# A change to a kernel

A Trainium2 kernel in Tile. Each change is traced through the code before it is run; then its result is given, and at the end why.

## The kernel

This version passes the check below.

~~~python
from contextlib import ExitStack
import concourse.bass as bass
import concourse.tile as tile
from concourse import mybir
from concourse._compat import with_exitstack
from concourse.masks import make_identity
F32 = mybir.dt.float32
BF16 = mybir.dt.bfloat16
F16 = mybir.dt.float16
I32 = mybir.dt.int32
AF = mybir.ActivationFunctionType
OP = mybir.AluOpType
AX = mybir.AxisListType
P = 128
ALPHA = 0.2
EPS = 1e-5
TILES = 35
GT = 5
PITCH = 36
CHUNK = 12
RUN = 64
KC = 4
def bcast(ap, parts=P):
    return bass.AP(tensor=ap.tensor, offset=ap.offset, ap=[[0, parts], *[list(x) for x in ap.ap]])
@with_exitstack
def kernel_body(ctx: ExitStack, tc: tile.TileContext, x, src, dst, w_heads, b_heads, a_heads,
                        g_heads, beta_heads, w_out, b_out, a_out, g_out, beta_out, router, w1, b1, w2, b2,
                        out):
    nc = tc.nc
    N, F = x.shape
    E = src.shape[0]
    H, D = b_heads.shape
    HD = H * D
    R1 = HD + H
    R2 = F + 1
    NE = w1.shape[0]
    KF = F // P
    KH = HD // P
    NB = -(-N // P)
    LAST = N - (NB - 1) * P
    EP = P - 1
    W = CHUNK * KC
    SEGS = -(-E // (EP * W))
    EC = SEGS * W
    REST = E - (EP - 1) * EC
    assert 3 * W <= REST <= EC
    CAP = TILES * P
    PIT = PITCH * P
    SLOTS = NB * PIT + E + RUN
    assert 2 * NB <= P and RUN <= (PITCH - TILES) * P
    CB = 7
    assert NB % CB == 0
    tiles = [TILES] * NB
    mean_tiles = (E - N) * LAST // N + LAST
    tiles[NB - 1] = min(TILES, -(-(mean_tiles + 256) // (P * GT)) * GT)
    RBL = 3
    NCH = -(-NB // RBL)
    ZROW = NB * P
    dram = ctx.enter_context(tc.tile_pool(name="dram", bufs=1, space=bass.MemoryType.DRAM))
    srt = dram.tile([2 * SLOTS, 1], F16, name="srt")
    srow = dram.tile([NB * PIT], BF16, name="srow")
    tab1 = dram.tile([NB * P + 1, R1], F32, name="tab1")
    ssrc1 = dram.tile([NB * P, H], F32, name="ssrc1")
    tab2 = dram.tile([NB * P + 1, R2], F32, name="tab2")
    const = ctx.enter_context(tc.tile_pool(name="const", bufs=1))
    banks = {}
    def psum_of(stage, es, **bufs):
        assert sum(bufs.values()) <= 8
        banks["pool"] = es.enter_context(tc.tile_pool(name=f"psum_{stage}", bufs=1, space=bass.MemoryType.PSUM))
        banks["bufs"] = bufs
    def bank(tag, name):
        return banks["pool"].tile([P, 512], F32, tag=tag, name=name, bufs=banks["bufs"][tag])
    ident = const.tile([P, P], F32, name="ident")
    make_identity(nc, ident)
    iota_n = const.tile([P, P], F32, name="iota_n")
    nc.gpsimd.iota(iota_n, pattern=[[1, P]], base=0, channel_multiplier=0, allow_small_or_imprecise_dtypes=True)
    iota_p = const.tile([P, 1], F32, name="iota_p")
    nc.gpsimd.iota(iota_p, pattern=[[0, 1]], base=0, channel_multiplier=1, allow_small_or_imprecise_dtypes=True)
    iota_e = const.tile([P, NE], F32, name="iota_e")
    nc.gpsimd.iota(iota_e, pattern=[[1, NE]], base=0, channel_multiplier=0, allow_small_or_imprecise_dtypes=True)
    zero = const.tile([1, R1], F32, name="zero")
    nc.vector.memset(zero, 0.0)
    nc.sync.dma_start(tab1[ZROW:, :], zero)
    nc.sync.dma_start(tab2[ZROW:, :], zero[:, :R2])
    dst_idx = [const.tile([P, RBL * PITCH], I32, name=f"dst_idx{c}") for c in range(NCH)]
    sloc = [const.tile([P, RBL * PITCH], F32, name=f"sloc{c}") for c in range(NCH)]
    over_i = const.tile([1, 1], I32, name="over_i")
    good = const.tile([P, 1], F32, name="good")
    s1 = const.tile([P, NB, H], F32, name="s1")
    s2 = const.tile([P, NB, 1], F32, name="s2")
    sel1 = const.tile([P, NB, 3, H], BF16, name="sel1")
    sel2 = const.tile([P, NB, 3, 1], BF16, name="sel2")
    def pieces(pool, to, of, k):
        left = pool.tile([P, NB, k], F32, name=f"left{k}")
        nc.vector.tensor_copy(to[:, :, 0, :], of)
        nc.vector.tensor_sub(left, of, to[:, :, 0, :])
        nc.vector.tensor_copy(to[:, :, 1, :], left)
        nc.vector.tensor_sub(left, left, to[:, :, 1, :])
        nc.vector.tensor_copy(to[:, :, 2, :], left)
    mid = ctx.enter_context(tc.tile_pool(name="mid_c", bufs=1))
    C2 = F + 2
    sort = ExitStack()
    psum_of("sort", sort, up=1, pos=1, run=1, pt=1, ph=2, pk=2)
    sp = sort.enter_context(tc.tile_pool(name="sort", bufs=1))
    sw = sort.enter_context(tc.tile_pool(name="sort_w", bufs=2))
    src_i = sp.tile([EP, EC], I32, name="src_i")
    dst_i = sp.tile([EP, EC], I32, name="dst_i")
    dig = sp.tile([EP, EC], F16, name="dig")
    kept = sp.tile([EP, 2, EC], F16, name="kept")
    tmp = sp.tile([EP, EC], I32, name="tmp")
    tmp2 = sp.tile([EP, EC], I32, name="tmp2")
    def load_edges(engine, to, of, lo, hi):
        rows = of[:(EP - 1) * EC].rearrange("(p c) -> p c", c=EC)
        for r0, r1 in ((0, P - 16), (P - 16, EP - 1)):
            engine.dma_start(to[r0:r1, lo:hi], rows[r0:r1, lo:hi])
        hi = min(hi, REST)
        engine.dma_start(to[EP - 1:, lo:hi], of[(EP - 1) * EC + lo:(EP - 1) * EC + hi].rearrange("(p c) -> p c", p=1))
    def blocks_of(lo, hi):
        nc.vector.tensor_single_scalar(tmp[:, lo:hi], src_i[:, lo:hi], 7, op=OP.logical_shift_right)
        nc.scalar.copy(dig[:, lo:hi], tmp[:, lo:hi])
    def numbers_kept():
        nc.vector.tensor_scalar(tmp, src_i, P - 1, 3, op0=OP.bitwise_and, op1=OP.logical_shift_left)
        nc.vector.tensor_single_scalar(tmp2, dst_i, 10, op=OP.logical_shift_right)
        nc.vector.scalar_tensor_tensor(kept[:, 0, :], tmp, 8.0, tmp2, op0=OP.add, op1=OP.add)
        nc.vector.tensor_single_scalar(tmp, dst_i, 1023, op=OP.bitwise_and)
        nc.scalar.copy(kept[:, 1, :], tmp)
    block_no = sp.tile([EP, NB, KC], F16, name="block_no")
    place_no = sp.tile([EP, RUN, KC], F16, name="place_no")
    before = sp.tile([P, P], F16, name="before")
    eye = sp.tile([P, P], F16, name="eye")
    ones = sp.tile([P, P], F32, name="ones")
    none = sp.tile([P, NB * PITCH], F16, name="none")
    whats = [sp.tile([EP, CHUNK, P, KC], F16, name=f"what{i}") for i in range(2)]
    B2 = 2 * NB
    start = sp.tile([P, 1], F32, name="start")
    count = sp.tile([P, SEGS * KC], F16, name="count")
    end = sp.tile([P, 1 + SEGS * KC], F32, name="end")
    left = sp.tile([EP, EC], F16, name="left")
    seg = [{} for _ in range(SEGS)]
    def by_column(of, g):
        return of[:, g * W:(g + 1) * W].rearrange("p (j k) -> p j k", k=KC)
    def over(of, n):
        return of[:, :, None, :].to_broadcast([EP, CHUNK, n, KC])
    def each(of, n):
        return of[:, None, :, :].to_broadcast([EP, CHUNK, n, KC])
    def lefts(g0, g1):
        cols = slice(g0 * W, g1 * W)
        digs = dig[:, cols].rearrange("p (s j k) -> p s j k", j=CHUNK, k=KC)
        to = left[:, cols].rearrange("p (s j k) -> p s j k", j=CHUNK, k=KC)
        nc.vector.memset(left[:, cols], 0.0)
        for d in range(1, CHUNK):
            same = sw.tile([EP, 10, CHUNK - 1, KC], F16, name="same")[:, :g1 - g0, d - 1:, :]
            nc.vector.tensor_tensor(same, digs[:, :, d:, :], digs[:, :, :CHUNK - d, :], op=OP.is_equal)
            nc.vector.tensor_add(to[:, :, d:, :], to[:, :, d:, :], same)
    def rows_of_blocks(g):
        here = seg[g]["here"] = sw.tile([EP, CHUNK, NB, KC], F16, name="here", bufs=5)
        nc.vector.tensor_tensor(here, over(by_column(dig, g), NB), each(block_no, NB), op=OP.is_equal)
    def counts_before(g):
        here = seg[g]["here"]
        up_ps = bank("up", "up_ps")
        for j in range(CHUNK):
            nc.tensor.matmul(up_ps[:, :NB * KC], before[:EP, :], here[:, j].rearrange("p b k -> p (b k)"),
                             start=(j == 0), stop=(j == CHUNK - 1))
        up = seg[g]["up"] = sw.tile([P, NB, KC], F16, name="up", bufs=3)
        nc.scalar.copy(up.rearrange("p b k -> p (b k)"), up_ps[:, :NB * KC])
        for i in range(2):
            nc.sync.dma_start(count[i * NB:(i + 1) * NB, g * KC:(g + 1) * KC], up[EP:, :, :])
    def places_before(g):
        mine = seg[g]["mine"] = sw.tile([EP, CHUNK, NB, KC], F16, name="mine", bufs=3)
        nc.vector.tensor_mul(mine, seg[g]["here"], each(seg[g]["up"][:EP], NB))
    def places(g):
        mine = seg[g]["mine"]
        pos = seg[g]["pos"] = bank("pos", "pos")
        for b in range(NB):
            nc.tensor.matmul(pos[:, :W], eye[:EP, :], mine[:, :, b, :], start=(b == 0), stop=(b == NB - 1))
    def both_sides(g):
        place = sw.tile([EP, W], F16, name="place")
        nc.vector.tensor_add(place, seg[g]["pos"][:EP, :W], left[:, g * W:(g + 1) * W])
        slot = seg[g]["slot"] = sw.tile([EP, CHUNK, RUN, KC], F16, name="slot")
        nc.vector.tensor_tensor(slot, over(place.rearrange("p (j k) -> p j k", k=KC), RUN), each(place_no, RUN),
                                op=OP.is_equal)
        for i in range(2):
            nc.vector.tensor_mul(whats[g % 2][:, :, i * NB:(i + 1) * NB, :], seg[g]["here"],
                                 over(by_column(kept[:, i], g), NB))
        c0 = g * KC
        nc.vector.tensor_tensor_scan(end[:B2, 1 + c0:1 + c0 + KC], count[:B2, c0:c0 + KC], count[:B2, c0:c0 + KC],
                                     initial=end[:B2, c0:c0 + 1], op0=OP.add, op1=OP.max)
        to = seg[g]["to"] = sw.tile([P, KC], I32, name="to")
        nc.vector.tensor_copy(to[:B2], end[:B2, c0:c0 + KC])
    def append(g):
        run_ps = bank("run", "run_ps")
        for k in range(KC):
            for j in range(CHUNK):
                nc.tensor.matmul(run_ps[:, k * RUN:(k + 1) * RUN], whats[g % 2][:, j, :, k], seg[g]["slot"][:, j, :, k],
                                 start=(j == 0), stop=(j == CHUNK - 1))
        run = sw.tile([P, KC, RUN], F16, name="run", bufs=3)
        nc.scalar.copy(run[:B2].rearrange("p k r -> p (k r)"), run_ps[:B2, :KC * RUN])
        for k in range(KC):
            nc.gpsimd.indirect_dma_start(
                out=srt, out_offset=bass.IndirectOffsetOnAxis(ap=seg[g]["to"][:B2, k:k + 1], axis=0),
                in_=run[:B2, k, :], in_offset=None)
        seg[g] = None
    C1 = HD + 2 * H
    wt = sp.tile([P, KF, C1], F32, name="wt")
    bias = sp.tile([P, C1], F32, name="bias")
    a_s = [sp.tile([P, H, D], F32, name=f"a_{i}") for i in range(2)]
    chunks = {}
    blocks = {}
    def feature_weights():
        pr = sp.tile([P, H, D], F32, name="pr")
        for i in range(2):
            to = slice(HD + i * H, HD + (i + 1) * H)
            for of in [wt[:, k, :] for k in range(KF)] + [bias]:
                nc.vector.tensor_mul(pr, of[:, :HD].rearrange("p (h d) -> p h d", h=H), a_s[i])
                nc.vector.tensor_reduce(of[:, to], pr, axis=AX.X, op=OP.add)
    def load_x(c):
        xc = sw.tile([P, CB, F], F32, name="xc", bufs=3)
        c0 = c * CB
        full = min(CB, N // P - c0)
        if full < CB:
            nc.vector.memset(xc[:, full, :], 0.0)
            nc.sync.dma_start(xc[:LAST, full, :], x[(NB - 1) * P:, :])
        nc.sync.dma_start(xc[:, :full, :], x[c0 * P:(c0 + full) * P, :].rearrange("(b p) f -> p b f", p=P))
        chunks[c] = {"x": xc}
    def spread(c):
        st = sw.tile([P, CB, nc.vector.BN_STATS_DIM], F32, name="st")
        mv = chunks[c]["mv"] = sw.tile([P, CB, 2], F32, name="mv")
        for i in range(CB):
            nc.vector.bn_stats(st[:, i, :], chunks[c]["x"][:, i, :])
            nc.vector.bn_aggr(mv[:, i, :], st[:, i, :])
        rstd = chunks[c]["rstd"] = sw.tile([P, CB], F32, name="rstd")
        nc.vector.tensor_scalar_add(rstd, mv[:, :, 1], EPS)
        nc.scalar.activation(rstd, rstd, AF.Sqrt)
    def scales(c):
        rstd = chunks[c]["rstd"]
        nc.vector.reciprocal(rstd, rstd)
        shift = chunks[c]["shift"] = sw.tile([P, CB], F32, name="shift")
        nc.vector.scalar_tensor_tensor(shift, chunks[c]["mv"][:, :, 0], -1.0, rstd, op0=OP.mult, op1=OP.mult)
    def normed_x(b):
        c, i = chunks[b // CB], b % CB
        xn = blocks[b] = sw.tile([P, F], F32, name="xn", bufs=3)
        nc.scalar.activation(xn, c["x"][:, i, :], AF.Identity, scale=c["rstd"][:, i:i + 1], bias=c["shift"][:, i:i + 1])
    def turned_x(b):
        pt = bank("pt", "pt")
        for k in range(KF):
            nc.tensor.transpose(pt[:, k * P:(k + 1) * P], blocks[b][:, k * P:(k + 1) * P], ident)
        blocks[b] = pt
    def turned_copy(b):
        xt = sw.tile([P, KF, P], F32, name="xt", bufs=3)
        nc.scalar.copy(xt.rearrange("p k n -> p (k n)"), blocks[b][:, :F])
        blocks[b] = xt
    def products(b):
        ph = bank("ph", "ph")
        pk = bank("pk", "pk")
        for to, cols in ((ph, slice(0, HD)), (pk[:, :2 * H], slice(HD, C1))):
            for k in range(KF):
                nc.tensor.matmul(to, blocks[b][:, k, :], wt[:, k, cols], start=(k == 0), stop=(k == KF - 1))
        blocks[b] = ph, pk
    def table_rows(b):
        ph, pk = blocks.pop(b)
        row = sw.tile([P, C1], F32, name="row", bufs=3)
        nc.vector.tensor_add(row[:, HD:], pk[:, :2 * H], bias[:, HD:])
        nc.vector.tensor_add(row[:, :HD], ph, bias[:, :HD])
        nc.scalar.copy(s1[:, b, :], row[:, R1:])
        nc.sync.dma_start(tab1[b * P:(b + 1) * P, :], row[:, :R1])
    def tick(n):
        for stage, behind in ((table_rows, 4), (products, 3), (turned_copy, 2), (turned_x, 1), (normed_x, 0)):
            if 0 <= n - behind < NB:
                stage(n - behind)
        if (n + 3) % CB == 0 and n + 3 < NB:
            spread((n + 3) // CB)
        if (n + 1) % CB == 0 and n + 1 < NB:
            scales((n + 1) // CB)
            if (n + 1) // CB + 2 < NB // CB:
                load_x((n + 1) // CB + 2)
    gam = mid.tile([P, KH], F32, name="gam")
    bet = mid.tile([P, KH], F32, name="bet")
    wo = mid.tile([P, KH, C2], F32, name="wo")
    bo = mid.tile([P, C2], F32, name="bo")
    ao = sp.tile([P, 2, F], F32, name="ao")
    ones_m = sp.tile([P, P], F32, name="ones_m")
    def load_middle():
        with nc.allow_non_contiguous_dma(reason="a column of 128 features"):
            nc.sync.dma_start(gam, g_heads.rearrange("h d -> (h d)").rearrange("(k p) -> p k", p=P))
            nc.sync.dma_start(bet, beta_heads.rearrange("h d -> (h d)").rearrange("(k p) -> p k", p=P))
        nc.sync.dma_start(wo[:, :, :F], w_out.rearrange("(k p) n -> p k n", p=P))
        nc.sync.dma_start(bo[:, :F], bcast(b_out))
        nc.sync.dma_start(ao, bcast(a_out.rearrange("(s f) -> s f", s=2)))
    def middle_weights():
        pr = sp.tile([P, F], F32, name="pr_m")
        for i in range(2):
            for of in [wo[:, k, :] for k in range(KH)] + [bo]:
                nc.vector.scalar_tensor_tensor(pr, of[:, :F], 1.0, ao[:, 1 - i, :], op0=OP.mult, op1=OP.mult,
                                               accum_out=of[:, F + i:F + i + 1])
        pw = bank("ph", "pw")
        for k in range(KH):
            nc.tensor.matmul(pw[:, :C2], ones_m, wo[:, k, :], start=(k == 0), stop=(k == KH - 1))
        nc.vector.tensor_sub(bo, bo, pw[:, :C2])
    with tc.manual_schedule():
        load_edges(nc.sync, src_i, src, 0, 3 * W)
        nc.vector.memset(src_i[:, REST:], NB * P)
        nc.vector.memset(dst_i[:, REST:], 0)
        load_edges(nc.sync, src_i, src, 3 * W, EC)
        load_edges(nc.scalar, dst_i, dst, 0, EC)
        nc.scalar.dma_start(wt[:, :, :HD], w_heads.rearrange("(k p) n -> p k n", p=P))
        nc.scalar.dma_start(bias[:, :HD], bcast(b_heads.rearrange("h d -> (h d)")))
        for i, part in enumerate((a_heads[:, D:], a_heads[:, :D])):
            nc.scalar.dma_start(a_s[i], bcast(part))
        for c in range(2):
            load_x(c)
        nc.gpsimd.iota(block_no, pattern=[[1, NB], [0, KC]], base=0, channel_multiplier=0,
                       allow_small_or_imprecise_dtypes=True)
        nc.gpsimd.iota(place_no, pattern=[[1, RUN], [0, KC]], base=0, channel_multiplier=0,
                       allow_small_or_imprecise_dtypes=True)
        nc.gpsimd.memset(none, 0.0)
        for what in whats:
            nc.gpsimd.memset(what[:, :, 2 * NB:, :], 0.0)
        for i in range(2):
            nc.sync.dma_start(srt[i * SLOTS:i * SLOTS + NB * PIT, :].rearrange("(p c) k -> p (c k)", p=P), none)
        nc.vector.tensor_scalar(before, iota_n, iota_p, None, op0=OP.is_gt)
        nc.vector.tensor_copy(eye, ident)
        nc.vector.memset(ones, 1.0)
        nc.vector.memset(ones_m, 1.0)
        nc.vector.tensor_single_scalar(start, iota_p, float(NB), op=OP.is_ge)
        nc.vector.tensor_scalar_mul(start, start, float(SLOTS - NB * PIT))
        nc.vector.scalar_tensor_tensor(start, iota_p, float(PIT), start, op0=OP.mult, op1=OP.add)
        nc.vector.tensor_copy(end[:, :1], start)
        blocks_of(0, 3 * W)
        stages = [(both_sides, 1), (append, 0), (places_before, 3), (places, 2), (rows_of_blocks, 5), (counts_before, 4)]
        FIRST = -5
        ticks = list(range(-3, NB + 4))
        todo = {FIRST + 1: [lambda: blocks_of(3 * W, EC), numbers_kept, lambda: lefts(0, 4)], FIRST + 2: [feature_weights],
                1: [lambda: lefts(4, 14)], 4: [load_middle], 7: [lambda: lefts(14, 24)], 15: [lambda: lefts(24, SEGS)],
                20: [middle_weights]}
        spent = 0
        for t in range(FIRST, SEGS):
            for n, (stage, ahead) in enumerate(stages):
                if 0 <= t + ahead < SEGS:
                    stage(t + ahead)
                if n in (1, 5):
                    due = len(ticks) * (2 * (t + 1) + (n + 3) // 4) // (2 * SEGS)
                    if spent < min(due, len(ticks)):
                        tick(ticks[spent])
                        spent += 1
            for of in todo.pop(t, []):
                of()
        assert spent == len(ticks) and not todo
        most = sp.tile([P, 2], F32, name="most")
        nc.vector.tensor_reduce(most[:NB, :1], count[:NB], axis=AX.X, op=OP.max)
        nc.vector.tensor_single_scalar(most[:NB, :1], most[:NB, :1], float(RUN), op=OP.is_gt)
        nc.vector.tensor_sub(most[:NB, 1:], end[:NB, SEGS * KC:], start[:NB])
        room = sp.tile([P, 1], F32, name="room")
        nc.vector.tensor_single_scalar(room, iota_p, float(NB - 1), op=OP.is_ge)
        nc.vector.tensor_scalar(room, room, float((tiles[NB - 1] - TILES) * P), float(CAP), op0=OP.mult, op1=OP.add)
        nc.vector.tensor_tensor(most[:NB, 1:], most[:NB, 1:], room[:NB], op=OP.is_gt)
        over_ps = bank("pos", "over_ps")
        nc.tensor.matmul(over_ps[:, :2], ones[:NB, :], most[:NB, :], start=True, stop=True)
        nc.vector.tensor_reduce(good, over_ps[:, :2], axis=AX.X, op=OP.max)
        nc.vector.tensor_scalar_min(good, good, 1.0)
        nc.vector.tensor_copy(over_i, good[:1, :])
        nc.vector.tensor_scalar(good, good, -1.0, 1.0, op0=OP.mult, op1=OP.add)
        pieces(sp, sel1, s1, H)
        nc.sync.dma_start(ssrc1.rearrange("(b p) h -> p b h", p=P), s1)
    sort.close()
    def read_back(pool, c):
        n = min(RBL, NB - c * RBL) * PITCH
        t0 = c * RBL * PIT
        got = pool.tile([P, 2, P], F16, name="got", bufs=2)
        for i in range(2):
            nc.sync.dma_start(got[:n, i, :], srt[i * SLOTS + t0:i * SLOTS + t0 + n * P, :].rearrange(
                "(t p) k -> t (p k)", p=P))
        yield
        num = pool.tile([P, P], I32, name="num")
        nc.vector.tensor_scalar_mul(num[:n], got[:n, 0, :], good[:n])
        own = pool.tile([P, P], I32, name="own")
        nc.vector.tensor_single_scalar(own[:n], num[:n], 3, op=OP.logical_shift_right)
        lf = pool.tile([P, P], F32, name="lf")
        nc.vector.tensor_scalar_add(lf[:n], own[:n], -1.0)
        nc.vector.tensor_single_scalar(num[:n], num[:n], 7, op=OP.bitwise_and)
        df = pool.tile([P, P], F32, name="df")
        nc.vector.scalar_tensor_tensor(df[:n], num[:n], 1024.0, got[:n, 1, :], op0=OP.mult, op1=OP.add)
        void = pool.tile([P, P], F32, name="void")
        nc.vector.tensor_single_scalar(void[:n], lf[:n], 0.0, op=OP.is_lt)
        nc.vector.scalar_tensor_tensor(df[:n], void[:n], float(2 * ZROW), df[:n], op0=OP.mult, op1=OP.add)
        nc.vector.tensor_scalar_min(df[:n], df[:n], float(ZROW))
        lb = pool.tile([P, P], BF16, name="lb", bufs=2)
        nc.vector.tensor_copy(lb[:n], lf[:n])
        pe = bank("mid", "pe")
        nc.tensor.transpose(pe[:, :n], df[:n, :], ident[:n, :n])
        nc.tensor.transpose(pe[:, P:P + n], lf[:n, :], ident[:n, :n])
        yield
        nc.sync.dma_start(srow[t0:t0 + n * P].rearrange("(t p) -> t p", p=P), lb[:n])
        nc.vector.tensor_copy(dst_idx[c][:, :n], pe[:, :n])
        nc.vector.tensor_copy(sloc[c][:, :n], pe[:, P:P + n])
    def edge_weights(pool, ee, sc):
        lr = pool.tile(list(sc.shape), F32, name="lr", bufs=2)
        nc.vector.scalar_tensor_tensor(lr, sc, ALPHA, sc, op0=OP.mult, op1=OP.max)
        nc.scalar.activation(ee, lr, AF.Exp, scale=-1.0)
    def edges(es, layer, table, sel, k, width, block_done, more=None):
        row = width + k
        GB = 6 if k > 1 else 8
        RB = 6
        eb = es.enter_context(tc.tile_pool(name=f"edge_b{layer}", bufs=1))
        if k > 1:
            iota_ps = bank("iota", "iota_ps")
            nc.vector.tensor_copy(iota_ps[:, :P], iota_n)
        groups = [(b, g) for b in range(NB) for g in range(tiles[b] // GT)]
        now = [{} for _ in groups]
        accs = {}
        def tile_of(n, name, shape, bufs, dtype=F32):
            now[n][name] = eb.tile(shape, dtype, name=name, bufs=bufs)
            return now[n][name]
        def where(n):
            b, g = groups[n]
            return b, b // RBL, (b % RBL) * PITCH + g * GT
        def sources(n):
            b, g = groups[n]
            r0 = b * PIT + g * GT * P
            nc.sync.dma_start(tile_of(n, "rb", [P, GT * P], RB, BF16), bcast(srow[r0:r0 + GT * P]))
        def gather(n):
            b, c, t0 = where(n)
            gt = tile_of(n, "gt", [P, GT, row], GB)
            for j in range(GT):
                nc.gpsimd.indirect_dma_start(
                    out=gt[:, j, :], out_offset=None, in_=table,
                    in_offset=bass.IndirectOffsetOnAxis(ap=dst_idx[c][:, t0 + j:t0 + j + 1], axis=0))
        def one_hot(n):
            nc.vector.tensor_scalar(tile_of(n, "ot", [P, GT * P], 3, BF16), now[n]["rb"], iota_p, None, op0=OP.is_equal)
        def source_sums(n):
            ot = now[n]["ot"]
            ps = now[n]["ps"] = bank("ps", "ps")
            for j in range(GT):
                nc.tensor.matmul(ps[:, j * 3 * k:(j + 1) * 3 * k], ot[:, j * P:(j + 1) * P],
                                 sel[:, groups[n][0]].rearrange("p t k -> p (t k)"), start=True, stop=True)
        def weigh(n):
            ssum = eb.tile([P, GT, k], F32, name="ssum", bufs=2)
            nc.vector.tensor_reduce(ssum, now[n]["ps"][:, :GT * 3 * k].rearrange("p (j t k) -> p j k t", j=GT, t=3),
                                    axis=AX.X, op=OP.add)
            nc.vector.tensor_add(ssum, ssum, now[n]["gt"][:, :, width:])
            if k > 1:
                ee = now[n]["ee"] = bank("ee", "ee")[:, :GT * k].rearrange("p (j k) -> p j k", j=GT)
            else:
                ee = tile_of(n, "ee", [P, GT, k], 3)
            edge_weights(eb, ee, ssum)
        def messages(n):
            b, c, t0 = where(n)
            gt, ee = now[n]["gt"], now[n]["ee"]
            hot = tile_of(n, "hot", [P, GT, P], 3)
            sl = sloc[c][:, t0:t0 + GT]
            if k > 1:
                nc.vector.tensor_tensor(hot, iota_ps[:, None, :P].to_broadcast([P, GT, P]),
                                        sl[:, :, None].to_broadcast([P, GT, P]), op=OP.is_equal)
                msg = tile_of(n, "msg", [P, GT, width], 3)
                nc.vector.tensor_mul(msg.rearrange("p j (h d) -> p j h d", h=k),
                                     gt[:, :, :width].rearrange("p j (h d) -> p j h d", h=k),
                                     ee[:, :, :, None].to_broadcast([P, GT, k, width // k]))
            else:
                now[n]["msg"] = gt
                for j in range(GT):
                    nc.vector.tensor_scalar(hot[:, j, :], iota_n, sl[:, j:j + 1], ee[:, j, :],
                                            op0=OP.is_equal, op1=OP.mult)
        def add(n):
            b, g = groups[n]
            last = tiles[b] // GT - 1
            if g == 0:
                accs[b] = bank("acc", "acc")
            for j in range(GT):
                nc.tensor.matmul(accs[b][:, :width], now[n]["hot"][:, j, :], now[n]["msg"][:, j, :width],
                                 start=(g == 0 and j == 0), stop=(g == last and j == GT - 1))
            now[n] = None
            return b if g == last else None
        stages = [(weigh, 2), (messages, 1), (source_sums, 4), (add, 0), (one_hot, 5), (sources, 5 + RB), (gather, GB)]
        running = []
        t = -5 - RB
        with tc.manual_schedule():
            if layer == 1:
                for _ in read_back(eb, 0):
                    pass
                running.append((t, read_back(eb, 1)))
            while t < len(groups) or running or (more and more(len(groups))):
                if layer == 1 and 0 <= t < len(groups) and t % (RBL * TILES // GT) == 0:
                    c = groups[t][0] // RBL + 2
                    if c < NCH:
                        running.append((t, read_back(eb, c)))
                for stage, ahead in stages:
                    if 0 <= t + ahead < len(groups):
                        b = stage(t + ahead)
                        if b is not None:
                            running.append((t + 2, block_done(b, accs.pop(b)[:, :width])))
                for of in list(running):
                    if of[0] <= t and next(of[1], True):
                        running.remove(of)
                if more and t < len(groups):
                    more()
                t += 1
    def every_edge(es, layer, table, ssrc, k, width):
        row = width + k
        rows = NB * P
        EP = 125
        EC = E // EP
        assert EP * EC == E
        gd = es.enter_context(tc.tile_pool(name=f"any_d{layer}", bufs=1, space=bass.MemoryType.DRAM))
        gc = es.enter_context(tc.tile_pool(name=f"any_c{layer}", bufs=1))
        gw = es.enter_context(tc.tile_pool(name=f"any_w{layer}", bufs=1))
        sums = gd.tile([rows + P, width], F32, name=f"sums{layer}")
        zeros = gc.tile([P, width], F32, name="zeros")
        nc.vector.memset(zeros, 0.0)
        for b in range(NB + 1):
            nc.sync.dma_start(sums[b * P:(b + 1) * P, :], zeros)
        lower = gc.tile([P, P], F32, name="lower")
        nc.vector.tensor_scalar(lower, iota_n, iota_p, None, op0=OP.is_lt)
        with tc.For_i(0, EC, 1) as i:
            si = gw.tile([EP, 1], I32, name="si")
            nc.sync.dma_start(si, src.rearrange("(p c) -> p c", p=EP)[:, bass.ds(i, 1)])
            di = gw.tile([EP, 1], I32, name="di")
            nc.sync.dma_start(di, dst.rearrange("(p c) -> p c", p=EP)[:, bass.ds(i, 1)])
            gt = gw.tile([EP, row], F32, name="gt_any")
            nc.gpsimd.indirect_dma_start(out=gt, out_offset=None, in_=table,
                                         in_offset=bass.IndirectOffsetOnAxis(ap=di, axis=0))
            sg = gw.tile([EP, k], F32, name="sg")
            nc.gpsimd.indirect_dma_start(out=sg, out_offset=None, in_=ssrc,
                                         in_offset=bass.IndirectOffsetOnAxis(ap=si, axis=0))
            nc.vector.tensor_add(sg, sg, gt[:, width:])
            ee = gw.tile([EP, k], F32, name="ee_any")
            edge_weights(gw, ee, sg)
            hv = gt[:, :width].rearrange("p (h d) -> p h d", h=k)
            nc.vector.tensor_mul(hv, hv, ee[:, :, None].to_broadcast([EP, k, width // k]))
            sf = gw.tile([EP, 1], F32, name="sf")
            nc.vector.tensor_copy(sf, si)
            wide = gw.tile([EP, P], F32, name="wide")
            nc.vector.tensor_copy(wide, sf.to_broadcast([EP, P]))
            pt = bank("pt", "pt_any")
            nc.tensor.transpose(pt[:, :EP], wide, ident[:EP, :EP])
            same = gw.tile([EP, EP], F32, name="same")
            nc.vector.tensor_scalar(same, pt[:EP, :EP], sf, None, op0=OP.is_equal)
            prev = gw.tile([EP, EP], F32, name="prev")
            nc.vector.tensor_mul(prev, same, lower[:EP, :EP])
            many = gw.tile([EP, 1], F32, name="many")
            nc.vector.tensor_reduce(many, prev, axis=AX.X, op=OP.max)
            to = gw.tile([EP, 1], F32, name="to")
            nc.vector.tensor_scalar(to, iota_p[:EP], float(rows), sf, op0=OP.add, op1=OP.subtract)
            nc.vector.scalar_tensor_tensor(to, to, many, sf, op0=OP.mult, op1=OP.add)
            ti = gw.tile([EP, 1], I32, name="ti")
            nc.vector.tensor_copy(ti, to)
            acc = bank("acc", "acc_any")
            nc.tensor.matmul(acc[:EP, :width], same, gt[:, :width], start=True, stop=True)
            old = gw.tile([EP, width], F32, name="old")
            nc.gpsimd.indirect_dma_start(out=old, out_offset=None, in_=sums,
                                         in_offset=bass.IndirectOffsetOnAxis(ap=ti, axis=0))
            nc.vector.tensor_add(old, old, acc[:EP, :width])
            nc.gpsimd.indirect_dma_start(out=sums, out_offset=bass.IndirectOffsetOnAxis(ap=ti, axis=0),
                                         in_=old, in_offset=None)
        return sums
    def middle(ms):
        mw = ms.enter_context(tc.tile_pool(name="mid_w", bufs=2))
        def block_done(b, acc):
            av = acc.rearrange("p (h d) -> p h d", h=H)
            mean = mw.tile([P, H], F32, name="mean")
            nc.vector.tensor_reduce(mean, av, axis=AX.X, op=OP.add)
            nc.vector.tensor_scalar_mul(mean, mean, 1.0 / D)
            hc = mw.tile([P, H, D], F32, name="hc")
            nc.vector.tensor_sub(hc, av, mean[:, :, None].to_broadcast([P, H, D]))
            sq = mw.tile([P, H, D], F32, name="sq")
            nc.scalar.activation(sq, hc, AF.Square)
            yield
            rs = mw.tile([P, H], F32, name="rs")
            nc.vector.tensor_reduce(rs, sq, axis=AX.X, op=OP.add)
            nc.vector.tensor_scalar(rs, rs, 1.0 / D, EPS, op0=OP.mult, op1=OP.add)
            nc.scalar.activation(rs, rs, AF.Sqrt)
            yield
            nc.vector.reciprocal(rs, rs)
            nc.vector.tensor_mul(hc, hc, rs[:, :, None].to_broadcast([P, H, D]))
            hf = hc.rearrange("p h d -> p (h d)")
            pt = bank("mid", "pt2")
            for k in range(KH):
                nc.tensor.transpose(pt[:, k * P:(k + 1) * P], hf[:, k * P:(k + 1) * P], ident)
            yield
            yield
            ht = mw.tile([P, KH, P], F32, name="ht")
            ex = mw.tile([P, KH, P], F32, name="ex")
            for k in range(KH):
                nc.scalar.activation(ht[:, k, :], pt[:, k * P:(k + 1) * P], AF.Relu, scale=gam[:, k:k + 1],
                                     bias=bet[:, k:k + 1])
                nc.scalar.activation(ex[:, k, :], pt[:, k * P:(k + 1) * P], AF.Exp, scale=gam[:, k:k + 1],
                                     bias=bet[:, k:k + 1])
            yield
            nc.vector.scalar_tensor_tensor(ht, ex, 1.0, ht, op0=OP.min, op1=OP.add)
            ph = bank("mid", "ph2")
            for k in range(KH):
                nc.tensor.matmul(ph[:, :C2], ht[:, k, :], wo[:, k, :], start=(k == 0), stop=(k == KH - 1))
            yield
            yield
            row = mw.tile([P, C2], F32, name="row2")
            nc.vector.tensor_add(row, ph[:, :C2], bo)
            nc.sync.dma_start(tab2[b * P:(b + 1) * P, :], row[:, :R2])
            nc.vector.tensor_copy(s2[:, b, :], row[:, R2:])
        return block_done
    def tail(ts):
        BB = 4
        tp = ts.enter_context(tc.tile_pool(name="tok_c", bufs=1))
        tw = ts.enter_context(tc.tile_pool(name="tok_w", bufs=2))
        gam2 = tp.tile([P, F], F32, name="gam2")
        nc.scalar.dma_start(gam2, bcast(g_out))
        bet2 = tp.tile([P, F], F32, name="bet2")
        nc.scalar.dma_start(bet2, bcast(beta_out))
        rws = tp.tile([P, KF, NE], F32, name="rws")
        nc.scalar.dma_start(rws, router.rearrange("(k p) e -> p k e", p=P))
        w1s = tp.tile([P, NE, KF, F], F32, name="w1s")
        nc.scalar.dma_start(w1s, w1.rearrange("e (k p) n -> p e k n", p=P))
        b1s = tp.tile([P, NE, KF], F32, name="b1s")
        nc.scalar.dma_start(b1s, b1)
        b2s = tp.tile([NE, F], F32, name="b2s")
        nc.scalar.dma_start(b2s, b2)
        w2s = tp.tile([P, NE, KF, F], F32, name="w2s")
        for e in range(NE):
            nc.scalar.dma_start(w2s[:, e], w2[e].rearrange("(k p) n -> p k n", p=P))
        def load_x(c0):
            xq = tw.tile([P, BB, F], F32, name="xq", bufs=4)
            nb = min(BB, NB - c0)
            full = min(nb, N // P - c0)
            if full < nb:
                nc.vector.memset(xq[:, full, :], 0.0)
                nc.sync.dma_start(xq[:LAST, full, :], x[(NB - 1) * P:, :])
            if full:
                nc.sync.dma_start(xq[:, :full, :], x[c0 * P:(c0 + full) * P, :].rearrange("(b p) f -> p b f", p=P))
            return xq
        def scale_of(of):
            s6 = tw.tile([P, nc.vector.BN_STATS_DIM], F32, name="s6")
            m2 = tw.tile([P, 2], F32, name="m2")
            nc.vector.bn_stats(s6, of)
            nc.vector.bn_aggr(m2, s6)
            r = tw.tile([P, 1], F32, name="r")
            nc.vector.tensor_scalar_add(r, m2[:, 1:], EPS)
            nc.scalar.activation(r, r, AF.Sqrt)
            return m2, r
        def normed(to, of, m2, r):
            nc.vector.reciprocal(r, r)
            nc.vector.tensor_scalar(to, of, m2[:, 0:1], r, op0=OP.subtract, op1=OP.mult)
        state = {"next": load_x(0), "credit": 0.0}
        todo = []
        def block_done(b, acc):
            i = b % BB
            c0 = b - i
            nb = min(BB, NB - c0)
            if i == 0:
                while len(todo) > 1:
                    more(1)
                state["x"] = state["next"]
                if c0 + BB < NB:
                    state["next"] = load_x(c0 + BB)
                state["tokt"] = tw.tile([P, KF, BB * P], F32, name="tokt", bufs=3)
                state["logits"] = tw.tile([P, BB, NE], F32, name="logits", bufs=3)
            xq, tokt, logits = state["x"], state["tokt"], state["logits"]
            xc = xq[:, i, :]
            m2, r = scale_of(acc)
            yield
            hb = tw.tile([P, F], F32, name="hb")
            normed(hb, acc, m2, r)
            nc.vector.tensor_mul(hb, hb, gam2)
            nc.vector.tensor_add(hb, hb, bet2)
            ex = tw.tile([P, F], F32, name="ex2")
            nc.scalar.activation(ex, hb, AF.Exp)
            yield
            nc.vector.tensor_scalar(ex, ex, 1.0, -1.0, op0=OP.min, op1=OP.add)
            nc.vector.scalar_tensor_tensor(ex, hb, 0.0, ex, op0=OP.max, op1=OP.add)
            nc.vector.tensor_add(xc, xc, ex)
            m2, r = scale_of(xc)
            yield
            tok = tw.tile([P, F], F32, name="tok")
            normed(tok, xc, m2, r)
            nc.vector.tensor_add(xc, xc, tok)
            pt = bank("pt", "pt3")
            for k in range(KF):
                nc.tensor.transpose(pt[:, k * P:(k + 1) * P], tok[:, k * P:(k + 1) * P], ident)
            yield
            yield
            nc.scalar.copy(tokt[:, :, i * P:(i + 1) * P], pt[:, :F].rearrange("p (k n) -> p k n", k=KF))
            yield
            pl = bank("pt", "pl")
            for k in range(KF):
                nc.tensor.matmul(pl[:, :NE], tokt[:, k, i * P:(i + 1) * P], rws[:, k, :],
                                 start=(k == 0), stop=(k == KF - 1))
            yield
            yield
            nc.vector.tensor_copy(logits[:, i, :], pl[:, :NE])
            if i == nb - 1:
                comb = tw.tile([P, BB, NE], F32, name="comb", bufs=3)
                yield from routes(logits[:, :nb, :], nb, comb[:, :nb])
                todo.append(experts(c0, nb, xq, tokt, comb))
        def routes(logits, nb, comb):
            def over_experts(v):
                return v[:, :, None].to_broadcast([P, nb, NE])
            def scratch(name, *dims):
                return tw.tile([P, BB, *dims], F32, name=name)[:, :nb]
            iota_b = iota_e[:, None, :].to_broadcast([P, nb, NE])
            red = scratch("red")
            nc.vector.tensor_reduce(red, logits, axis=AX.X, op=OP.max)
            nc.vector.tensor_sub(logits, logits, over_experts(red))
            prob = scratch("prob", NE)
            nc.scalar.activation(prob, logits, AF.Exp)
            yield
            nc.vector.tensor_reduce(red, prob, axis=AX.X, op=OP.add)
            nc.vector.reciprocal(red, red)
            nc.vector.tensor_mul(prob, prob, over_experts(red))
            tops = []
            for i in range(2):
                top = scratch(f"top{i}")
                nc.vector.tensor_reduce(top, prob, axis=AX.X, op=OP.max)
                eq = scratch(f"eq{i}", NE)
                nc.vector.tensor_tensor(eq, prob, over_experts(top), op=OP.is_equal)
                nc.vector.scalar_tensor_tensor(eq, eq, -float(NE), iota_b, op0=OP.mult, op1=OP.add)
                lowest = scratch(f"lowest{i}")
                nc.vector.tensor_reduce(lowest, eq, axis=AX.X, op=OP.min)
                nc.vector.tensor_scalar_add(lowest, lowest, float(NE))
                one = scratch(f"one{i}", NE)
                nc.vector.tensor_tensor(one, iota_b, over_experts(lowest), op=OP.is_equal)
                if i == 0:
                    nc.vector.scalar_tensor_tensor(prob, one, -2.0, prob, op0=OP.mult, op1=OP.add)
                tops.append((top, one))
                yield
            (t0, o0), (t1, o1) = tops
            nc.vector.tensor_add(red, t0, t1)
            nc.vector.tensor_scalar_max(red, red, 1e-12)
            nc.vector.reciprocal(red, red)
            for t, o in tops:
                nc.vector.tensor_mul(t, t, red)
                nc.vector.tensor_mul(o, o, over_experts(t))
            nc.vector.tensor_add(comb, o0, o1)
        def experts(c0, nb, xq, tokt, comb):
            W = nb * P
            pairs = [(i, min(i + 2, nb)) for i in range(0, nb, 2)]
            ct = tw.tile([NE, BB * P], F32, name="ct")
            def combine():
                pc = bank("ffn", "pc")
                for i in range(nb):
                    nc.tensor.transpose(pc[:NE, i * P:(i + 1) * P], comb[:, i, :], ident)
                return lambda: nc.vector.tensor_copy(ct[:, :W], pc[:NE, :W])
            def biases(lo, hi):
                pb2 = bank("ffn", "pb2")
                for i in range(lo, hi):
                    nc.tensor.matmul(pb2[:, (i - lo) * F:(i - lo + 1) * F], ct[:, i * P:(i + 1) * P], b2s,
                                     start=True, stop=True)
                return lambda: nc.vector.tensor_add(
                    xq[:, lo:hi, :], xq[:, lo:hi, :], pb2[:, :(hi - lo) * F].rearrange("p (i f) -> p i f", f=F))
            def inner(e, f, h1):
                ph = bank("ffn", "ph3")
                for k in range(KF):
                    nc.tensor.matmul(ph[:, :W], w1s[:, e, k, f * P:(f + 1) * P], tokt[:, k, :W],
                                     start=(k == 0), stop=(k == KF - 1))
                return lambda: nc.scalar.activation(h1[:, f, :W], ph[:, :W], AF.Gelu, bias=b1s[:, e, f:f + 1])
            def outer(e, lo, hi, h1):
                py = bank("ffn", "py")
                for i in range(lo, hi):
                    for k in range(KF):
                        nc.tensor.matmul(py[:, (i - lo) * F:(i - lo + 1) * F], h1[:, k, i * P:(i + 1) * P],
                                         w2s[:, e, k, :], start=(k == 0), stop=(k == KF - 1))
                def take():
                    for i in range(lo, hi):
                        nc.vector.scalar_tensor_tensor(xq[:, i, :], py[:, (i - lo) * F:(i - lo + 1) * F],
                                                       comb[:, i, e:e + 1], xq[:, i, :], op0=OP.mult, op1=OP.add)
                return take
            def all_steps():
                yield combine()
                h1s = {}
                for e in range(NE + 1):
                    if e < NE:
                        h1s[e] = tw.tile([P, KF, BB * P], F32, name="h1")
                        for f in range(KF):
                            yield inner(e, f, h1s[e])
                    for lo, hi in pairs:
                        if e == 0:
                            yield biases(lo, hi)
                        else:
                            yield outer(e - 1, lo, hi, h1s[e - 1])
            behind = []
            todo_steps = all_steps()
            while True:
                if len(behind) > 1:
                    behind.pop(0)()
                take = next(todo_steps, None)
                if take is None:
                    break
                behind.append(take)
                yield True
            for take in behind:
                take()
                yield True
            if c0 + nb == NB:
                nc.sync.dma_start(out[(NB - 1) * P:, :], xq[:LAST, nb - 1, :])
                nb -= 1
            if nb:
                nc.sync.dma_start(out[c0 * P:(c0 + nb) * P, :].rearrange("(b p) f -> p b f", p=P), xq[:, :nb, :])
        def more(steps=None):
            if steps is None:
                state["credit"] = min(state["credit"] + 1.5, 2.0)
                steps = int(state["credit"])
                state["credit"] -= steps
            some = bool(todo)
            while todo and steps:
                if next(todo[0], None):
                    steps -= 1
                else:
                    todo.pop(0)
            return some
        return block_done, more
    with ExitStack() as es:
        psum_of("first", es, acc=2, ps=2, ee=2, mid=1, iota=1)
        edges(es, 1, tab1, sel1, H, HD, middle(es))
        pieces(es.enter_context(tc.tile_pool(name="sel2", bufs=1)), sel2, s2, 1)
    with ExitStack() as es:
        psum_of("second", es, acc=2, ps=2, ffn=3, pt=1)
        done, more = tail(es)
        edges(es, 2, tab2, sel2, 1, F, done, more)
    with tc.If(nc.values_load(over_i[:1, :1], min_val=0, max_val=1) > 0):
        with ExitStack() as es:
            psum_of("first_any", es, acc=2, pt=2, mid=1)
            sums = every_edge(es, 1, tab1, ssrc1, H, HD)
            done = middle(es)
            bw = es.enter_context(tc.tile_pool(name="back", bufs=2))
            for b in range(NB):
                got = bw.tile([P, HD], F32, name="got")
                nc.sync.dma_start(got, sums[b * P:(b + 1) * P, :])
                for _ in done(b, got):
                    pass
        with ExitStack() as es:
            psum_of("second_any", es, acc=1, pt=2, ffn=3)
            gd = es.enter_context(tc.tile_pool(name="any_s", bufs=1, space=bass.MemoryType.DRAM))
            ssrc2 = gd.tile([NB * P, 1], F32, name="ssrc2")
            with nc.allow_non_contiguous_dma(reason="one element of a node"):
                nc.sync.dma_start(ssrc2.rearrange("(b p) h -> p b h", p=P), s2)
            sums = every_edge(es, 2, tab2, ssrc2, 1, F)
            done, more = tail(es)
            bw = es.enter_context(tc.tile_pool(name="back2", bufs=2))
            for b in range(NB):
                got = bw.tile([P, F], F32, name="got2")
                nc.sync.dma_start(got, sums[b * P:(b + 1) * P, :])
                for _ in done(b, got):
                    pass
                more(NE * 64)
def kernel(**inputs):
    import numpy as np
    import concourse.bacc as bacc
    from concourse.bass_utils import run_bass_kernel_spmd
    a = {k: np.asarray(v) for k, v in inputs.items()}
    H, D, F = a["L0_gnn_W_heads"].shape
    NE = a["L0_ffn_b1"].shape[0]
    laid = {
        "x": a["x"],
        "src": a["src"],
        "dst": a["dst"],
        "w_heads": a["L0_gnn_W_heads"].transpose(2, 0, 1).reshape(F, H * D),
        "b_heads": a["L0_gnn_b_heads"],
        "a_heads": a["L0_gnn_a_heads"],
        "g_heads": a["L0_gnn_g_heads"],
        "beta_heads": a["L0_gnn_beta_heads"],
        "w_out": a["L0_gnn_W_out"].T,
        "b_out": a["L0_gnn_b_out"],
        "a_out": a["L0_gnn_a_out"],
        "g_out": a["L0_gnn_g_out"],
        "beta_out": a["L0_gnn_beta_out"],
        "router": a["L0_ffn_router_w"].T,
        "w1": a["L0_ffn_w1"],
        "b1": a["L0_ffn_b1"].reshape(NE, F // P, P).transpose(2, 0, 1),
        "w2": a["L0_ffn_w2"],
        "b2": a["L0_ffn_b2"],
    }
    nc = bacc.Bacc("TRN2", target_bir_lowering=False, num_devices=1)
    arrays, args = {}, []
    for name, v in laid.items():
        v = np.ascontiguousarray(v)
        arrays[f"in_{name}_dram"] = v
        args.append(nc.dram_tensor(f"in_{name}_dram", v.shape, mybir.dt.from_np(v.dtype), kind="ExternalInput").ap())
    args.append(nc.dram_tensor("out_dram", a["x"].shape, F32, kind="ExternalOutput").ap())
    with tile.TileContext(nc) as tc:
        kernel_body(tc, *args)
    r = run_bass_kernel_spmd(nc, [arrays], core_ids=[0])
    return r.results[0]["out_dram"]
~~~

## The check

Each version is built for the chip and then run in the instruction-level simulator with its race detector on. The run must end, and the outputs must be finite and agree with the reference within bounds. A version can fail by a data race, a semaphore race, a deadlock, NaN or inf, wrong values, a read of memory that it has not written, or a refusal by the build. The simulator fills memory that was never written with NaN and refuses most reads of bytes that still belong to an earlier tile. Tile gives a tile its slot at its first write; tiles of one tag take their slots in the order in which the code first writes them, while other ready work may be reordered; a deadlock over slots is found when the kernel is built.

## Change 1, to the kernel above

~~~diff
--- before.py
+++ after.py
@@ -445,12 +445,12 @@
         def messages(n):
             b, c, t0 = where(n)
             gt, ee = now[n]["gt"], now[n]["ee"]
-            hot = tile_of(n, "hot", [P, GT, P], 3)
+            hot = tile_of(n, "hot", [P, GT, P], 4 if k > 1 else 5)
             sl = sloc[c][:, t0:t0 + GT]
             if k > 1:
                 nc.vector.tensor_tensor(hot, iota_ps[:, None, :P].to_broadcast([P, GT, P]),
                                         sl[:, :, None].to_broadcast([P, GT, P]), op=OP.is_equal)
-                msg = tile_of(n, "msg", [P, GT, width], 3)
+                msg = tile_of(n, "msg", [P, GT, width], 4)
                 nc.vector.tensor_mul(msg.rearrange("p j (h d) -> p j h d", h=k),
                                      gt[:, :, :width].rearrange("p j (h d) -> p j h d", h=k),
                                      ee[:, :, :, None].to_broadcast([P, GT, k, width // k]))
@@ -478,7 +478,7 @@
                     pass
                 running.append((t, read_back(eb, 1)))
             while t < len(groups) or running or (more and more(len(groups))):
-                if layer == 1 and 0 <= t < len(groups) and t % (RBL * TILES // GT) == 0:
+                if layer == 1 and 0 <= t < len(groups) and t % (RBL * TILES // GT) == TILES // GT - 2:
                     c = groups[t][0] // RBL + 2
                     if c < NCH:
                         running.append((t, read_back(eb, c)))
@@ -486,7 +486,7 @@
                     if 0 <= t + ahead < len(groups):
                         b = stage(t + ahead)
                         if b is not None:
-                            running.append((t + 2, block_done(b, accs.pop(b)[:, :width])))
+                            running.append((t + 3, block_done(b, accs.pop(b)[:, :width])))
                 for of in list(running):
                     if of[0] <= t and next(of[1], True):
                         running.remove(of)
@@ -585,9 +585,11 @@
                                      bias=bet[:, k:k + 1])
             yield
             nc.vector.scalar_tensor_tensor(ht, ex, 1.0, ht, op0=OP.min, op1=OP.add)
+            yield
             ph = bank("mid", "ph2")
             for k in range(KH):
                 nc.tensor.matmul(ph[:, :C2], ht[:, k, :], wo[:, k, :], start=(k == 0), stop=(k == KH - 1))
+            yield
             yield
             yield
             row = mw.tile([P, C2], F32, name="row2")
@@ -674,12 +676,14 @@
                 nc.tensor.transpose(pt[:, k * P:(k + 1) * P], tok[:, k * P:(k + 1) * P], ident)
             yield
             yield
+            yield
             nc.scalar.copy(tokt[:, :, i * P:(i + 1) * P], pt[:, :F].rearrange("p (k n) -> p k n", k=KF))
             yield
             pl = bank("pt", "pl")
             for k in range(KF):
                 nc.tensor.matmul(pl[:, :NE], tokt[:, k, i * P:(i + 1) * P], rws[:, k, :],
                                  start=(k == 0), stop=(k == KF - 1))
+            yield
             yield
             yield
             nc.vector.tensor_copy(logits[:, i, :], pl[:, :NE])
~~~

### Trace

1. The hunks in order.
   - `hot` goes from 3 to 4 slots (layer 1) or 5 (layer 2), and `msg` from 3 to 4.
   - `read_back` starts at `t % 21 == 5` instead of 0. It touches tag `mid` (`pe`), `dst_idx`, `sloc` and `srow`.
   - `block_done` starts at t+3 instead of t+2.
   - `middle` gets a yield before `ph2` and one more before its read (tag `mid`, one bank).
   - `tail` gets a yield before the `tokt` copy and one before the `logits` copy (tag `pt`, one bank).

2. Sizes. `ph` is a [P,512] bank that takes HD columns, so HD=512. A hot slot is 5·128·4 = 2560 B and a msg slot is 5·512·4 = 10240 B. Layer 1 grows by 12800 B and layer 2 by 5120 B. In layer 1, six `gt` slots take about 62 KB, four `msg` 41 KB, `hot` 10 KB, and the rest some 60 KB. That is well under the roughly 208 KiB the Trainium skill gives as usable. Space closes.

3. Do the indices move too late for their readers? Chunk m+2 is now started at 21m+5 and ends at 21m+7. Its first `sources` is for group 21m+42, at tick 21m+31, and `gather` comes later. Each m still meets t%21==5 once inside block 3m, so c=m+2 is unchanged. This closes.

4. Does `acc` stay free? `add` first writes acc(b) at 7b. Layer 1 reads it last at 7b+9 and layer 2 at 7b+10. acc(b+2) is written at 7b+14, so two banks suffice.

5. Tag `mid` before the change, full block b (7 groups, last add at 7b+6): `pt2` is written at 7b+10 and read at 7b+12; `ph2` is written at 7b+13 and read at 7b+15. `pe` is written at residue 1 and read at residue 2, in the gap before the next `pt2`.

6. After the change T0=7b+9. `pt2` is written at T0+2=7b+11 and read at 7b+13. The relu/exp sum comes at 7b+14, the `ph2` matmul at T0+6=7b+15, and the `row` add at T0+9=7b+18. The next full block writes its `pt2` at 7(b+1)+11=7b+18, the same tick. `running` holds b ahead of b+1, so the read is issued first. Slack is now zero.

7. Does `pe` fit? It is written at 21m+6. There the older block's `pt2` read (residue 6) precedes it in `running`, because that block was appended at residue 6 of the previous seven and `read_back` at residue 5. It is read at 21m+7, and `ph2` follows at residue 1. This closes for full blocks.

8. The last block is different: `tiles[NB - 1] = min(TILES, -(-(mean_tiles + 256) // (P * GT)) * GT)`. The `room` line adds `(tiles[NB - 1] - TILES) * P`, so a shorter last block is provided for. N and E are not printed. NB is a multiple of 7, E a multiple of 125, and `same` holds 10 segments, so 24<SEGS≤34. N=6250, E=206250 fits: NB=49, LAST=106, SEGS=34, REST=618. Then mean_tiles=3498, 3754/640 rounds up to 6, giving 30 tiles and 6 groups.

9. Last block B=48, last add at 7B+5=341, start 344, `pt2` transposes at 346. Block 47: last add 335, start 338, `ph2` written at 344, read at 347. So `bank("mid", "pt2")` for block 48 is first written at tick 346 while the only `mid` bank still belongs to block 47's `ph2`, whose reader is issued one tick later. Before the change these were 345 for the write and 344 for the read, in the right order.

10. Layer 2, tag `pt` with one bank. Block 47 starts at 338: `pt3` at 341, copy at 344, `pl` at 345, `logits` copy at 348. Block 48 starts at 344 and writes `pt3` at 347, again one tick before the read that frees the bank. The former spacing was read 345, write 346.

11. Would PE merely stall? No stage is left at ticks 346 and 347, so the vector add does not need the blocked transpose; the engines alone would form no cycle. The code is under `manual_schedule`, however. Taking its slots in written order, the transpose asks for a bank whose release comes after it. The stage list (`weigh` before `source_sums`, `one_hot` before `sources`) issues the freeing read first each time, consistent with that rule. No wrong data follows, as the slot is not handed over early.

12. Forecast: full blocks close with zero slack. The short last block most likely breaks the order of the single `mid` bank, with `pt` second, and the build is expected to report a slot deadlock. The uncertainty is the unprinted N and E and how strictly the manual order is kept across engines.

Verdict before the run: it deadlocks (chance of passing: 14 in 100).

### Result

The version passed the check. It also gave the right result on a Trainium2 chip.

## Why change 1 passed

A near version deadlocked:

~~~text
DeadlockException: Deadlock detected!
Tile pe_7633 (needed by I-7634, InstMatmult from kernel.py::389) is waiting for a slot of tag 'mid' of pool 'psum_first' (bufs=1); all of that tag's slots are held by ph2_7606.
Tile rb_7709 (needed by I-7710, InstDMACopy from kernel.py::419) is waiting for a slot of tag 'rb' (without tag= or offset=, a tile's tag is its name) of pool 'edge_b1' (bufs=6); all of that tag's slots are held by rb_7400, rb_7447, rb_7489, rb_7542, rb_7588, rb_7660.
[cut]
~~~

From that version to this one:

~~~diff
--- before.py
+++ after.py
@@ -479,5 +479,5 @@
                 running.append((t, read_back(eb, 1)))
             while t < len(groups) or running or (more and more(len(groups))):
-                if layer == 1 and 0 <= t < len(groups) and t % (RBL * TILES // GT) == 0:
+                if layer == 1 and 0 <= t < len(groups) and t % (RBL * TILES // GT) == TILES // GT - 2:
                     c = groups[t][0] // RBL + 2
                     if c < NCH:
@@ -487,5 +487,5 @@
                         b = stage(t + ahead)
                         if b is not None:
-                            running.append((t + 2, block_done(b, accs.pop(b)[:, :width])))
+                            running.append((t + 3, block_done(b, accs.pop(b)[:, :width])))
                 for of in list(running):
                     if of[0] <= t and next(of[1], True):
@@ -571,5 +571,4 @@
             nc.vector.reciprocal(rs, rs)
             nc.vector.tensor_mul(hc, hc, rs[:, :, None].to_broadcast([P, H, D]))
-            yield
             hf = hc.rearrange("p h d -> p (h d)")
             pt = bank("mid", "pt2")
@@ -591,4 +590,5 @@
             for k in range(KH):
                 nc.tensor.matmul(ph[:, :C2], ht[:, k, :], wo[:, k, :], start=(k == 0), stop=(k == KH - 1))
+            yield
             yield
             yield
@@ -672,8 +672,8 @@
             normed(tok, xc, m2, r)
             nc.vector.tensor_add(xc, xc, tok)
-            yield
             pt = bank("pt", "pt3")
             for k in range(KF):
                 nc.tensor.transpose(pt[:, k * P:(k + 1) * P], tok[:, k * P:(k + 1) * P], ident)
+            yield
             yield
             yield
@@ -684,4 +684,5 @@
                 nc.tensor.matmul(pl[:, :NE], tokt[:, k, i * P:(i + 1) * P], rws[:, k, :],
                                  start=(k == 0), stop=(k == KF - 1))
+            yield
             yield
             yield
@@ -808,5 +809,5 @@
         return block_done, more
     with ExitStack() as es:
-        psum_of("first", es, acc=2, ps=3, ee=1, mid=1, iota=1)
+        psum_of("first", es, acc=2, ps=2, ee=2, mid=1, iota=1)
         edges(es, 1, tab1, sel1, H, HD, middle(es))
         pieces(es.enter_context(tc.tile_pool(name="sel2", bufs=1)), sel2, s2, 1)
~~~

The tightest place is tag `mid`, with `mid=1`, shared by `pe`, `pt2` and `ph2`.

In the near version `read_back` starts at t=21m, so its `pe` transposes come at 21m+1. On that tick the older block 3m-2 has just written `ph2` (7b+15), whose `row` add comes at 21m+3. VectorE has `dst_idx[c]` copied from `pe` at 21m+2, ahead of that add. The transpose waits for the add, and the add stands behind the copy. The message names this pair: `pe_7633` waiting, slot held by `ph2_7606`. The full `rb` tag is likely a consequence, since `one_hot` also runs on VectorE.

Here `== TILES // GT - 2` puts `pe` at 21m+6, just after the older block's relu/exp reads of `pt2`. It is copied out at 21m+7, before `ph2` at 21m+8. The `t + 3` start and the removed yield cancel, leaving `pt2` at 7b+11. The added yield moves the `row` add to 7b+18, the tick of the next full block's `pt2`, and the older block is served first in `running`.

The deciding rule, read from the code and message: a slot wait is fatal when the freeing read stands behind work that needs the waiting tile.

The trace in hindsight. Steps 5 to 7 recount correctly and close the full blocks. Step 8 chose N=6250 and E=206250, which no line prints, so the short last block of steps 9 and 10 was a supposition.

Step 11 then went wrong. It found that "the engines alone would form no cycle", and overrode this with "Taking its slots in written order, the transpose asks for a bank whose release comes after it". The stage list was offered as support, but an order consistent with a rule does not prove it.

Even with six groups, block 47's `row` add needs only its earlier `ph2`. No VectorE line between ticks 346 and 347 reads block 48's `pt2`, so PE would only stall. In layer 2 the `logits` copy likewise needs only the earlier `pl`, and `more()` is not called there because t is past the groups and `running` is not empty. N and E are not printed, so the run does not show whether either case occurred. The trace's second fault, tag `pt`, is no deadlock in the passing version.

To carry over. When yields or start ticks move users of a one-slot PSUM tag under `manual_schedule`, find the read that frees the slot and check whether it, or anything ahead of it on its own engine, needs the waiting tile or work written behind the waiting write on that write's engine; a release written later is a deadlock only if that closes a cycle.
